# A change to a kernel

A Trainium2 kernel in raw Bass. Each change is traced through the code before it is run; then its result is given, and at the end why.

## The inputs

From the reference program:

~~~python
kernel_name = 'mk_adj_ffn_d1_adj_r2_1af256'
~~~

The reference program's inputs, by name, type and shape:

~~~text
x: float32 [8192, 128]
adj: float32 [8192, 8192]
L0_gnn_gcn_w: float32 [128, 128]
L0_gnn_gcn_b: float32 [128]
L0_gnn_ln_g: float32 [128]
L0_gnn_ln_b: float32 [128]
L0_gnn_w_in: float32 [128, 512]
L0_gnn_conv_w: float32 [256, 4]
L0_gnn_conv_b: float32 [256]
L0_gnn_w_xp: float32 [256, 40]
L0_gnn_w_dt: float32 [8, 256]
L0_gnn_b_dt: float32 [256]
L0_gnn_A_log: float32 [256, 16]
L0_gnn_D_skip: float32 [256]
L0_gnn_w_out: float32 [256, 128]
L0_ffn_W1: float32 [128, 512]
L0_ffn_b1: float32 [512]
L0_ffn_Wg: float32 [512, 8]
L0_ffn_bg: float32 [8]
L0_ffn_Wd: float32 [8, 512, 128]
L0_ffn_bd: float32 [8, 128]
~~~

## The kernel

This version passes the check below. Parts that the changes do not touch are left out, as marked.

~~~python
from contextlib import ExitStack
import concourse.bass as bass
from concourse import mybir
P = 128
T = 512
SLOTS = 16
GROUP = 2
RING = 4
BC_RING = 4
EPS = 1e-5
TAPS = 4
EXPERTS = 8
PICKS = 4
FLUSH = 5
REC = 2 * P + 2
OUT_SLOTS = (0, 10, 11, 12)
EVEN = (2,) * SLOTS
SHARE = (3, 3, 2, 3, 2, 2, 2, 1, 2, 2, 0, 3, 2, 3, 0, 2)
MAIN = {-2: EVEN, -1: (0, 1, 1, 0, 0, 1, 0, 0, 5, 1, 0, 1, 1, 1, 1, 0),
        0: (0, 0, 0, 0, 0, 0, 0, 3, 2, 2, 3, 2, 2, 3, 3, 3),
        1: (0, 0, 0, 2, 2, 2, 2, 2, 2, 2, 2, 2, 2, 2, 2, 2),
        2: (0, 0, 2, 2, 2, 2, 2, 2, 2, 2, 2, 2, 2, 2, 2, 2),
        3: (0, 3, 2, 2, 2, 2, 2, 2, 2, 2, 2, 2, 2, 2, 2, 3)}
LEAD = {0: (4, 3, 3, 3, 3, 3), 1: (4, 3, 2), 2: (3, 3), 3: (4,)}
FRONT = {0: (7, 7, 7, 7, 8, 8, 9, 10, 11, 12, 12, 13, 14, 15, 15, 15),
# ... lines 26 to 28 left out
ALU = mybir.AluOpType
ACT = mybir.ActivationFunctionType
# ... lines 31 to 34 left out
AX = mybir.AxisListType.X
BASE = 1 << 20
EXP_LN_SET = "natural_log_exp_and_others"
COLS = {}
# ... lines 39 to 43 left out
NCOLS = _at
def gnn_mamba_moe(nc, x_rows, x_cols, adj, vecs, consts, sel, gcn_w, w_in, w_xp, w_dt, w_out, W1, Wg, Wd, bd, out):
    J = x_rows.shape[1]
    N = x_cols.shape[1]
    TILES = N // T
    GROUPS = J // GROUP
    BLOCKS = T // P
    BATCHES = TILES - 4
    SPACE = EXPERTS * 2048
    assert TILES % 2 == 0 and TILES >= 6 and GROUPS % RING == 0 and GROUP * GROUPS == J
    with ExitStack() as ctx:
        def sb(name, shape, dt=F32):
            return ctx.enter_context(nc.sbuf_tensor(name, shape, dt))
        def bank(name, n=1):
            return ctx.enter_context(nc.psum_tensor(name, [P, n, T], F32))
# ... lines 59 to 85 left out
        bc_dram = nc.dram_tensor("bc_dram", (2, SLOTS, 2, T), F32)
# ... lines 87 to 94 left out
        H = sb("H", [P, 4, T])
# ... lines 96 to 105 left out
        bins = nc.dram_tensor("bins", (SPACE + EXPERTS * P, REC), F32)
        wd_rows = nc.dram_tensor("wd_rows", (EXPERTS, P, 4 * P + P // 2), F32)
        bd_parts = sb("bd_parts", [EXPERTS, 3, P], BF16)
        rec = sb("rec", [P, 2, BLOCKS, REC])
        xn_rows, x1_rows = rec[:, :, :, 0:P], rec[:, :, :, P:2 * P]
# ... lines 111 to 132 left out
        out_at = sb("out_at", [P, 2, PICKS], U32)
        got = sb("got", [P, 2, PICKS, REC])
# ... lines 135 to 137 left out
        o_sb = sb("o_sb", [P, 2, PICKS, P])
        late_ = nodes[:].rearrange("p j d -> p (j d)")
        def carve(first, n):
            return late_[:, first:first + n]
# ... lines 142 to 156 left out
        ps_e = bank("ps_e", 2)
        x_flat = x_rows.rearrange("p j c -> (p j) c")
        def vec(name, j=0, n=1):
            first = COLS[name][0] + j
            return vec_sb[:, first:first + n]
        def scratch(e, n):
            return (hidden, h_c)[e].rearrange("p a b n -> p (a b n)")[:, 0:n * P].rearrange("p (j d) -> p j d", d=P)
        def h_bank(k):
            return (ps_e[:, 0], ps_e[:, 1], ps_y[:, 0], ps_f[:, 1])[k]
        def lane_of(f):
            return ((front_a, H3, ps_f), (bt_sb, H2, ps_e))[f % 2]
        def rows_of(f):
            return (got[:, 0], got[:, 1], got_late[:, 0], got_late[:, 1], got[:, 0])[f]
        def experts_of(f):
            return (wd_ring[:, 0], wd_ring[:, 1], wd_late, wd_ring[:, 0], wd_ring[:, 1])[f]
        def dense_bank(n):
            return (ps_adj[:, 0], inject[:, 0], inject[:, 1], ps_y[:, 0])[n]
        def over_halves(ap):
            return ap.unsqueeze(1).broadcast_to([P, 2, T])
        def over_experts(ap):
            return ap.unsqueeze(2).broadcast_to([P, BLOCKS, EXPERTS])
        def over_picks(ap):
            return ap.unsqueeze(2).broadcast_to([P, EXPERTS, PICKS])
        def over_turns(ap):
            return ap.rearrange("p e m -> p (e m)").unsqueeze(1).broadcast_to([P, PICKS, EXPERTS * PICKS])
        def cells(ap):
            return ap.rearrange("p b c -> p (b c)")
        def over_blocks(ap):
            return ap.unsqueeze(1).broadcast_to([P, BLOCKS, EXPERTS])
        PER = {}
        def sem(name, per=1):
            s = ctx.enter_context(nc.semaphore(name))
            PER[name] = per
            return s
# ... lines 191 to 207 left out
        rows_ready, low_ready, rows_out = sem("rows_ready"), sem("low_ready"), sem("rows_out", 16)
        bc_in = [sem(f"bc_in{k}", 16 * SLOTS // BC_RING) for k in range(BC_RING)]
        dt_done, abs_ready, relu_ready, exp_ready, soft_ready, dt_ready, dtu_ready = (
            sem("dt_done", 2), sem("abs_ready", 2), sem("relu_ready", 2), sem("exp_ready", 2), sem("soft_ready", 2),
            sem("dt_ready"), sem("dtu_ready"))
        decay_ready, inject_ready, scan_ready = (
            sem("decay_ready", SLOTS), sem("inject_ready", SLOTS), sem("scan_ready", SLOTS))
        hc_ready, state_ready, y_step = sem("hc_ready", SLOTS), sem("state_ready", SLOTS), sem("y_step", SLOTS)
        y_ready, wout_done, x_in, x1_ready = sem("y_ready"), sem("wout_done"), sem("x_in", 16), sem("x1_ready")
        stat_step = sem("stat_step", 2 * BLOCKS + 1)
        mean_step, shift_ready = sem("mean_step", 3), sem("shift_ready")
        ln2_ready, rstd2_ready, xn_ready = sem("ln2_ready"), sem("rstd2_ready"), sem("xn_ready", BLOCKS)
        id_step = sem("id_step")
        xt_done, xt_ready = sem("xt_done"), sem("xt_ready")
        h_done, h_ready, logit_done = sem("h_done", 4), sem("h_ready", 4), sem("logit_done")
        gate_step, expo_ready, rank_done = sem("gate_step", 7), sem("expo_ready"), sem("rank_done")
        dest_step, scat_in = sem("dest_step", 5), sem("scat_in", 16 * BLOCKS)
        ctrl_step, flush_step = sem("ctrl_step", 10), sem("flush_step", 15)
        row_in, wd_in, out_in = ([sem(f"{n}{r}", 8 * PICKS) for r in range(2)] for n in ("row_in", "wd_in", "out_in"))
        bt_done, bt_ready = sem("bt_done"), sem("bt_ready")
        bh_done, bh_ready, by_done = sem("bh_done", 4), sem("bh_ready", 4), sem("by_done", PICKS)
        o_ready = sem("o_ready", PICKS + 1)
        row_late, wd_late_in = [sem(f"row_late{f}") for f in range(FLUSH)], [sem(f"wd_late{f}") for f in range(FLUSH)]
        dense_in, coef_ready, coef_t_done, coef_t_ready = (
            sem("dense_in"), sem("coef_ready"), sem("coef_t_done"), sem("coef_t_ready"))
        base_done, unit_done, sum_step, last_out = sem("base_done"), sem("unit_done"), sem("sum_step"), sem("last_out")
        class Count:
            def __init__(self, eng, i):
                self.eng, self.i = eng, i
            def value(self, s, d, n):
                v = (self.i + d) * PER[s.name] + n
                return v if v > 0 else None
            def landed(self, pair, d, r):
                self.wait(pair[r], d, 16 * PICKS - 8 * PICKS * r)
            def wait(self, s, d, n):
                v = self.value(s, d, n)
                if v is not None:
                    self.eng.wait_ge(s, v)
        def stages(i):
            live = lambda k: 0 <= k < TILES
            return dict(adjacency=live(i + 2), front=live(i + 1), mamba=live(i), ffn=live(i - 1), scatter=live(i - 2),
                        batch=0 <= i - 4 < BATCHES, late=0 <= i - 5 < BATCHES)
        def bodies(eng, body):
            for i in range(-2, TILES):
                body(i, i % 2, **stages(i))
        def by_scalar(i):
            return 5 <= i < TILES - 1
        def by_vector(eng, i):
            return Count(eng, i if i < 5 else i - (TILES - 6))
        def groups_at(i, s):
            found, tile = [], i + 1
            for table in (LEAD, MAIN):
                counts = table.get(i, () if table is LEAD else SHARE)
                if 0 <= tile < TILES and counts:
                    first = GROUPS - sum(counts) if table is LEAD else 0
                    at = first + sum(counts[:s])
                    found += [(tile, g) for g in range(at, at + (counts[s] if s < len(counts) else 0))]
                tile += 1
            return found
        def next_state(s, mamba, front):
            if s + 1 < SLOTS:
                return ((0, s + 1),) if mamba else ()
            return ((1, 0),) if front else ()
        block = ctx.enter_context(nc.Block())
        @block.sync
        def _(sp):
            def small_weights():
                sp.wait_ge(pad_ready, 1)
                for dst, src in ((vec_sb[:], vecs), (const_sb[:], consts), (gcn_sb[:], gcn_w), (win_sb[:], w_in),
                                 (wxp_sb[:], w_xp), (wdt_sb[:], w_dt[0:40]), (wout_sb[:], w_out), (w1_sb[:], W1), (wg_sb[:, :, 0:EXPERTS], Wg),
                                 (H[0:EXPERTS, 0, 0:P], bd[0:EXPERTS, 0])):
                    sp.dma_start(dst, src).then_inc(weights_in, 16)
            def expert_row(e):
                sp.dma_start(wd_rows.ap()[e, :, 0:4 * P].rearrange("p (k c) -> p k c", k=4), Wd[:, :, e]
                             ).then_inc(table_in, 16)
                sp.dma_start(wd_rows.ap()[e, :, 4 * P:], bd[0:1, 1, 0:P // 2].broadcast_to([P, P // 2])
                             ).then_inc(table_in, 16)
            def fill_first_blocks():
                sp.dma_start(bins.ap()[0:EXPERTS * P].rearrange("(p n) c -> p (n c)", p=P),
                             nodes[:].rearrange("p j d -> p (j d)")[:, 0:EXPERTS * REC]).then_inc(zero_in, 16)
            def fill_behind_tails():
                sp.wait_ge(tail_step, 2)
                for e in range(EXPERTS):
                    first = sp.value_load(tail_at[0:1, e:e + 1], min_val=0, max_val=SPACE - 1)
                    sp.dma_start(bins.ap()[bass.ds(first, P, EXPERTS)], spare).then_inc(swept, 16)
            def load_rows(dst, slot, done):
                for j in range(PICKS):
                    first = sp.value_load(row_at[0:1, slot, j:j + 1], min_val=0, max_val=SPACE - EXPERTS * (P - 1) - 1)
                    sp.dma_start(dst[:, j], bins.ap()[bass.ds(first, P, EXPERTS)]).then_inc(done, 16)
            def load_experts(dst, slot, done):
                for j in range(PICKS):
                    e = sp.value_load(owner[0:1, slot, j:j + 1], min_val=0, max_val=EXPERTS - 1)
                    sp.dma_start(dst[:, j], wd_rows.ap()[bass.ds(e, 1)].rearrange("a p n -> p (a n)")
                                 ).then_inc(done, 16)
            def body(i, p, adjacency, front, mamba, ffn, scatter, batch, late):
                c = Count(sp, i)
                q = 1 - p
                if i == TILES - 2:
                    sp.wait_ge(adj_used, GROUPS * TILES)
                    sp.dma_start(wd_dense, Wd).then_inc(dense_in, 16)
                    sp.dma_start(bd_cells, bd[0:BLOCKS * EXPERTS].rearrange("p b c -> p (b c)")).then_inc(dense_in, 16)
                for s in range(SLOTS):
                    for tile, g in groups_at(i, s):
                        dma = sp.dma_start(ring[:, g % RING], adj[tile, g])
                        used = tile * GROUPS + g - RING + 1
                        if used > 0:
                            dma.wait_op(adj_used, used, "sem-ge")
                        dma.then_inc(ring_in[g % RING], 16)
                        if (tile, g) == (0, RING - 1):
                            small_weights()
                    if i == 1 and s == 0:
                        fill_first_blocks()
                    if i == 3 and s % 2 == 0:
                        expert_row(s // 2)
                    if s == 0 and i == 4:
                        sp.wait_ge(table_in, 16 * 2 * EXPERTS)
                        sp.wait_ge(part_step, 6)
                        sp.dma_start(wd_rows.ap()[:, 0:3, 4 * P:],
                                     bd_parts[:].bitcast(F32)).then_inc(part_in, 16)
                    if s == 9 and batch:
                        sp.wait_ge(zero_in, 16)
                        c.wait(ctrl_step, -4, 10)
                        c.wait(scat_in, -2, 16 * BLOCKS)
                        c.wait(o_ready, -6, PICKS + 1)
                        load_rows(got[:, p], p, row_in[p])
                    if s == 10 and batch:
                        sp.wait_ge(part_in, 16)
                        c.wait(by_done, -6, PICKS)
                        load_experts(wd_ring[:, p], p, wd_in[p])
                    if s == 13 and i == TILES - 1:
                        fill_behind_tails()
                        c.wait(scat_in, -1, 16 * BLOCKS)
                        sp.wait_ge(swept, 16 * EXPERTS)
                        late_rows(0)
                        c.wait(o_ready, -4, PICKS + 1)
                        late_rows(1)
                        late_experts(0, -2)
                        late_experts(1, -2)
                        late_rows(2)
                        late_experts(2, None)
                    if s == (8 if ffn and not front else SLOTS - 1) and mamba:
                        used = c.value(x1_ready, 0, 0)
                        dma = sp.dma_start(x_tile[:], x_flat[i * T:(i + 1) * T, :].rearrange("(b p) c -> p b c", p=P))
                        if used is not None:
                            dma.wait_op(x1_ready, used, "sem-ge")
                        dma.then_inc(x_in, 16)
            def late_rows(f):
                sp.wait_ge(flush_step, 15 * f + 15)
                load_rows(rows_of(f), 2 + f, row_late[f])
            def late_experts(f, d):
                if d is not None:
                    Count(sp, BATCHES + f).wait(by_done, d, PICKS)
                load_experts(experts_of(f), 2 + f, wd_late_in[f])
            bodies(sp, body)
            late_rows(3)
            late_experts(3, -3)
            sp.wait_ge(o_ready, (BATCHES + 1) * (PICKS + 1))
            late_rows(4)
            late_experts(4, -3)
            sp.wait_ge(sum_step, 1 + 9 * BLOCKS)
            sp.dma_start(out[(TILES - 1) * T:, :].rearrange("(b p) c -> p b c", p=P), sums).then_inc(last_out, 16)
            for r in range(2):
                sp.wait_ge(out_in[r], 16 * PICKS * ((BATCHES + FLUSH + 1 - r) // 2))
            sp.wait_ge(last_out, 16)
        @block.gpsimd
        def _(pool):
            def constant(dst, pattern, base, lanes):
                nc.gpsimd.iota(dst, pattern, base=base, channel_multiplier=lanes,
                               allow_small_or_imprecise_dtypes=True).then_inc(start_c, 1)
            constant(lane[:], [[0, 1]], 0, 1)
            constant(need[:], [[0, 1]], BASE + EXPERTS, EXPERTS)
            constant(offset[:], [[0, EXPERTS], [EXPERTS * P, PICKS]], 0, 0)
            constant(head[:], [[1, EXPERTS]], 0, 0)
            constant(bt_sb[:, 0:P], [[1, P]], 0, 0)
            for q in range(2):
                constant(id_col[:, q], [[P, BLOCKS]], q * T - 2 * T, 1)
            def scatter_rows(q, b):
                nc.gpsimd.indirect_dma_start(
                    out=bins.ap(), out_offset=bass.IndirectOffsetOnAxis(ap=dest[:, b:b + 1], axis=0),
                    in_=rec[:, q, b], in_offset=None).then_inc(scat_in, 16)
            def scatter_out(r, j):
                nc.gpsimd.indirect_dma_start(
                    out=out, out_offset=bass.IndirectOffsetOnAxis(ap=out_at[:, r, j:j + 1], axis=0),
                    in_=o_sb[:, r, j], in_offset=None, bounds_check=N - 1, oob_is_err=False).then_inc(out_in[r], 16)
            def body(i, p, adjacency, front, mamba, ffn, scatter, batch, late):
                c = Count(pool, i)
                q = 1 - p
                fast = ffn and not front
                out_slots = (0, 3, 4, 5) if fast else OUT_SLOTS
                for s in range(SLOTS):
                    if late and s in out_slots:
                        c.wait(o_ready, -5, PICKS + 1)
                    if scatter and s == 1:
                        if i == 2:
                            pool.wait_ge(zero_in, 16)
                        c.wait(dest_step, -2, 5)
                        c.wait(xn_ready, -2, BLOCKS)
                        c.wait(id_step, -2, 1)
                    if fast and s in (6, 7):
                        c.wait(dest_step, -1, 5)
                        c.wait(xn_ready, -1, BLOCKS)
                        c.wait(id_step, -1, 1)
                        for b in (2 * s - 12, 2 * s - 11):
                            scatter_rows(q, b)
                    if mamba:
                        c.wait(scan_ready, 0, s + 1)
                        for d, t in next_state(s, mamba, front):
                            c.wait(inject_ready, d, t + 1)
                        c.wait(y_step, 0, s - 1)
                        nc.gpsimd.tensor_tensor(h_c[:, s % 2], hidden[:, s % 2],
                                                over_halves(bc_ring[:, s % BC_RING, 1]), ALU.mult
                                                ).then_inc(hc_ready, 1)
                    if late and s in out_slots:
                        scatter_out(q, out_slots.index(s))
                    if scatter and s in ((1, 2) if fast else (1, 2, 3, 4)):
                        for b in (2 * s - 2, 2 * s - 1) if fast else (s - 1,):
                            scatter_rows(p, b)
                    if fast and s in (10, 11):
                        c.wait(o_ready, -4, PICKS + 1)
                        for j in (2 * s - 20, 2 * s - 19):
                            scatter_out(p, j)
            bodies(pool, body)
            def store_rows(f):
                k = BATCHES + f
                Count(pool, k).wait(o_ready, 0, PICKS + 1)
                for j in range(PICKS):
                    scatter_out(k % 2, j)
            for f in range(FLUSH):
                store_rows(f)
        @block.scalar
        def _(act):
            part = J // 8
            for e in range(8):
                rows = slice(e * part, (e + 1) * part)
                act.dma_start(nodes[:, rows], x_rows[:, rows]).then_inc(node_in[e], 16)
            act.preload_act_table_set(EXP_LN_SET)
            for e in range(9):
                if e < 8:
                    act.wait_ge(node_cen, e + 1)
                    if e >= 2:
                        act.wait_ge(node_var, e - 1)
                    nc.scalar.activation(scratch(e % 2, part), nodes[:, e * part:(e + 1) * part],
                                         ACT.Square).then_inc(node_sq, 1)
                if e:
                    act.wait_ge(node_var, e)
                    rstd = row_rstd[:, (e - 1) * part:e * part]
                    nc.scalar.activation(rstd, rstd, ACT.Ln, bias=eps_col[:, 0:1], scale=1.0 / P).then_inc(node_ln, 1)
                    act.wait_ge(node_ln, e)
                    nc.scalar.activation(rstd, rstd, ACT.Exp, scale=-0.5).then_inc(node_rstd, 1)
            act.wait_ge(weights_in, 16 * 10)
            nc.scalar.activation(negA[:].rearrange("p a b -> p (a b)"), vec("A_log", 0, 32), ACT.Exp
# ... lines 459 to 463 left out
            def row_stats(i, q):
                c, own = Count(act, i), Count(act, i - 5)
                c.wait(x1_ready, -1, 1)
                c.wait(scat_in, -3, 16 * BLOCKS)
                for b in range(BLOCKS):
# ... lines 469 to 481 left out
                c.wait(ln2_ready, -1, 1)
                nc.scalar.activation(rstd2[:], rstd2[:], ACT.Exp, scale=-0.5).then_inc(rstd2_ready, 1)
            def logit_columns(c, front):
                c.wait(part_logits, -1, 1)
                if front:
                    c.wait(hn_ready, 1, 1)
                nc.scalar.activation(front_b[:], ps_y[:, 0], ACT.Identity, bias=bg_col[:, 0:1]).then_inc(cols_ready, 1)
            def body(i, p, adjacency, front, mamba, ffn, scatter, batch, late):
                c = Count(act, i)
# ... lines 491 to 493 left out
                def keep_state(s):
                    for d, t, live in ((0, s - 1, mamba), (-1, SLOTS - 1, ffn)):
                        if live and (t >= 0 if d == 0 else s == 0):
                            c.wait(scan_ready, d, t + 1)
                            nc.scalar.copy(state[:, :, t:t + 1], hidden[:, t % 2, :, T - 1:T]).then_inc(state_ready, 1)
                def exp_decay(s):
                    for d, t in next_state(s, mamba, front):
                        c.wait(dt_ready, d, 1)
                        c.wait(scan_ready, d, t - 1)
                        for h in range(2):
                            exp = nc.scalar.activation(decay[:, t % 2, h], dt_sb[:, p if d == 0 else q, h], ACT.Exp,
                                                       scale=negA[:, h, t:t + 1])
                        exp.then_inc(decay_ready, 1)
                def fetch_rows(s):
                    for d, t in ((0, s + 2), (1, s + 2 - SLOTS)):
                        if (mamba if d == 0 else front) and 0 <= t < SLOTS:
                            if t == 0:
                                c.wait(rows_out, d, 16)
                            c.wait(hc_ready, d, t - BC_RING + 1)
                            act.dma_start(bc_ring[:, t % BC_RING],
                                          bc_dram.ap()[p if d == 0 else q, t:t + 1].broadcast_to([P, 2, T])
                                          ).then_inc(bc_in[t % BC_RING], 16)
                for s in range(SLOTS):
# ... lines 517 to 533 left out
                    if front and s == f[3]:
                        c.wait(var_done, 1, 1)
                        nc.scalar.activation(front_b[:], ps_f[:, 1], ACT.Ln, bias=eps_col[:, 0:1]).then_inc(ln_ready, 1)
                        c.wait(ln_ready, 1, 1)
                        nc.scalar.activation(front_b[:], front_b[:], ACT.Exp, scale=-0.5).then_inc(rstd_ready, 1)
                    if by_scalar(i) and s == 4:
                        exp_decay(s)
                        row_stats(i, q)
                    if ffn and not by_scalar(i) and s == (2 if fast else 4):
# ... lines 543 to 545 left out
                        c.wait(ln2_ready, -1, 1)
                        nc.scalar.activation(rstd2[:], rstd2[:], ACT.Exp, scale=-0.5).then_inc(rstd2_ready, 1)
                    if ffn and s == (2 if fast else 5):
                        if by_scalar(i):
# ... lines 550 to 552 left out
                        for b in range(BLOCKS):
                            nc.scalar.activation(xn_rows[:, q, b], x1_rows[:, q, b], ACT.Identity,
                                                 bias=shift[:, b:b + 1], scale=rstd2[:, b:b + 1]).then_inc(xn_ready, 1)
                    if ffn and s == (3 if fast else 6):
                        c.wait(xt_done, -1, 1)
# ... lines 558 to 595 left out
                    if front and s == f[9]:
# ... lines 597 to 601 left out
                        c.wait(rows_ready, 1, 1)
                        act.dma_start(bc_dram.ap()[q].rearrange("s h n -> h s n"), rows_sb[:]).then_inc(rows_out, 16)
                    if ffn and fast and s == 5:
                        logit_columns(c, front)
                    if batch and s == (5 if fast else 10):
                        c.wait(bt_done, -4, 1)
                        c.wait(bh_done, -5, 4)
                        nc.scalar.copy(bt_sb[:], ps_e[:, 0]).then_inc(bt_ready, 1)
                    if front and s == f[11]:
                        c.wait(wout_done, 0, 0)
# ... lines 612 to 619 left out
                    if front and s == f[12]:
                        for h in range(2):
                            c.wait(abs_ready, 1, h + 1)
                            nc.scalar.activation(soft[:, h], soft[:, h], ACT.Exp, scale=-1.0).then_inc(exp_ready, 1)
                        for h in range(2):
                            c.wait(exp_ready, 1, h + 1)
                            nc.scalar.activation(soft[:, h], soft[:, h], ACT.Ln, bias=1.0).then_inc(soft_ready, 1)
                    if ffn and s == (6 if fast else 13):
                        c.wait(gate_step, -1, 2)
                        nc.scalar.activation(expo[:], logit[:], ACT.Exp).then_inc(expo_ready, 1)
                    if batch and s in ((6, 7) if fast else (11, 13)):
                        if s == (6 if fast else 11):
                            c.wait(by_done, -5, PICKS)
                        for k in (0, 1) if s in (6, 11) else (2, 3):
                            c.wait(bh_done, -4, k + 1)
                            nc.scalar.activation(H2[:, k], ps_e[:, 1 - k % 2], ACT.Gelu, bias=vec("b1", k)
                                                 ).then_inc(bh_ready, 1)
                        act.preload_act_table_set(EXP_LN_SET)
                    if not ahead and not middle and not (by_scalar(i) and s == 4):
                        exp_decay(s)
                    if ffn and not fast and s == 10:
                        logit_columns(c, front)
                    if fast and s == 9:
                        columns(0)
                    if fast and s == 10:
                        gelu(0, (0, 1))
                        act.preload_act_table_set(EXP_LN_SET)
                    if fast and s == 11:
                        columns(1)
                        gelu(0, (2, 3))
                        act.preload_act_table_set(EXP_LN_SET)
                    if fast and s in (12, 13):
                        gelu(1, (0, 1) if s == 12 else (2, 3))
                        act.preload_act_table_set(EXP_LN_SET)
                    if fast and s == 15:
                        columns(2)
                        gelu(2, (0, 1))
                        gelu(2, (2, 3))
            def columns(f):
                c = Count(act, BATCHES + f)
                cols, _, bank = lane_of(f)
                c.wait(bt_done, 0, 1)
                c.wait(bh_done, -2, 4)
                nc.scalar.copy(cols[:], bank[:, 0]).then_inc(bt_ready, 1)
            def gelu(f, ks):
                c = Count(act, BATCHES + f)
                _, hid, bank = lane_of(f)
                c.wait(by_done, -2, PICKS)
                for k in ks:
                    c.wait(bh_done, 0, k + 1)
                    nc.scalar.activation(hid[:, k], bank[:, 1 - k % 2], ACT.Gelu, bias=vec("b1", k)
                                         ).then_inc(bh_ready, 1)
            bodies(act, body)
            c = Count(act, TILES)
            by_vector(act, TILES).wait(stat_step, -1, 2 * BLOCKS)
            nc.scalar.activation(rstd2[:], moments[:, :, 1], ACT.Ln, bias=eps_col[:, 0:1]).then_inc(ln2_ready, 1)
            c.wait(ln2_ready, -1, 1)
            nc.scalar.activation(rstd2[:], rstd2[:], ACT.Exp, scale=-0.5).then_inc(rstd2_ready, 1)
            by_vector(act, TILES).wait(stat_step, -1, 2 * BLOCKS + 1)
            for b in range(BLOCKS):
                nc.scalar.activation(xn_rows[:, 1, b], x1_rows[:, 1, b], ACT.Identity,
                                     bias=shift[:, b:b + 1], scale=rstd2[:, b:b + 1]).then_inc(xn_ready, 1)
            c.wait(xt_done, -1, 1)
            nc.scalar.copy(xn_cols, ps_y[:, 0]).then_inc(xt_ready, 1)
# ... lines 684 to 698 left out
        def _(dve):
# ... lines 700 to 706 left out
            nc.vector.tensor_copy(tail[:], head[:]).then_inc(start_v, 1)
            nc.vector.tensor_scalar(head[:], head[:], -1.0, float(BASE), ALU.mult, ALU.add).then_inc(start_v, 1)
            part = J // 8
            def rows(ap, e):
                return ap[:, e * part:(e + 1) * part].unsqueeze(2).broadcast_to([P, part, P])
            for e in range(10):
                if e < 8:
# ... lines 714 to 717 left out
                    nc.vector.scalar_tensor_tensor(out=block_, in0=rows(row_sum, e), scalar=-1.0 / P, in1=block_,
                                                   op0=ALU.mult, op1=ALU.add).then_inc(node_cen, 1)
                if 1 <= e < 9:
                    dve.wait_ge(node_sq, e)
# ... lines 722 to 746 left out
            def control(c, d, r, flush):
                mark = flush_step if flush else ctrl_step
                def after(n):
                    if flush:
                        dve.wait_ge(flush_step, 15 * d + n)
                    else:
                        c.wait(ctrl_step, d, n)
                least = float(BASE + EXPERTS * (1 if flush else P))
                nc.vector.tensor_tensor(cand[:], over_picks(head[:]), offset[:], ALU.subtract).then_inc(mark, 1)
                after(1)
                nc.vector.tensor_tensor(has[:], cand[:], over_picks(tail[:]), ALU.add).then_inc(mark, 1)
                after(2)
                nc.vector.scalar_tensor_tensor(out=key[:], in0=has[:], scalar=least, in1=cand[:],
# ... lines 760 to 762 left out
                after(4)
                nc.vector.tensor_scalar(left[:], key[:], best[:, PICKS - 1:PICKS], None, ALU.is_ge).then_inc(mark, 1)
                nc.vector.tensor_scalar(row_at[:, r], best[:, 0:PICKS], -1.0, float(BASE), ALU.mult, ALU.add
                                        ).then_inc(mark, 1)
# ... lines 767 to 772 left out
                nc.vector.scalar_tensor_tensor(out=head[:], in0=taken[:], scalar=float(-EXPERTS * P), in1=head[:],
                                               op0=ALU.mult, op1=ALU.add).then_inc(mark, 1)
                nc.vector.tensor_scalar(row_at[:, r], row_at[:, r], SPACE - 1, None, ALU.bitwise_and
                                        ).then_inc(mark, 1)
                if flush:
# ... lines 778 to 786 left out
                    nc.vector.tensor_scalar(absent[:, r - 2], first_f[:], need[:, 0:1], float(1 << 30), ALU.is_lt,
                                            ALU.mult).then_inc(mark, 1)
            def finish(c, d, r, rows, bank, f=None):
                c.landed(out_in, d - 2, r)
                if f is None:
                    nc.vector.tensor_copy(out_at[:, r], rows[:, :, REC - 1]).then_inc(o_ready, 1)
                else:
                    nc.vector.tensor_tensor(out_at[:, r], rows[:, :, REC - 1], absent[:, f], ALU.max
                                            ).then_inc(o_ready, 1)
                c.wait(by_done, d, PICKS)
                for j in range(PICKS):
                    nc.vector.scalar_tensor_tensor(out=o_sb[:, r, j], in0=bank[:, j * P:(j + 1) * P],
                                                   scalar=rows[:, j, 2 * P:2 * P + 1], in1=rows[:, j, P:2 * P],
                                                   op0=ALU.mult, op1=ALU.add).then_inc(o_ready, 1)
            def choose(f):
                dve.wait_ge(flush_step, 15 * f)
                control(None, f, 2 + f, True)
            def finish_late(f):
                dve.wait_ge(row_late[f], 16 * PICKS)
                finish(Count(dve, BATCHES + f), 0, (BATCHES + f) % 2, rows_of(f), lane_of(f)[2][:, 1], f)
            def destinations(c, d):
                c.wait(rank_done, d, 1)
                c.wait(scat_in, d - 1, 16 * BLOCKS)
                counts = ps_y[:, 0, 0:BLOCKS * EXPERTS].rearrange("p (b e) -> p b e", b=BLOCKS)
                nc.vector.tensor_tensor(place[:], counts, over_blocks(tail[:]), ALU.add).then_inc(dest_step, 1)
                c.wait(dest_step, d, 1)
                nc.vector.tensor_tensor(place[:], place[:], pick_bf[:], ALU.mult).then_inc(dest_step, 1)
                c.wait(dest_step, d, 2)
                with nc.allow_low_precision(reason="one whole number and zeros are added"):
                    nc.vector.reduce_sum(dest[:], place[:], AX).then_inc(dest_step, 1)
                c.wait(dest_step, d, 3)
                nc.vector.tensor_scalar(dest[:], dest[:], SPACE - 1, None, ALU.bitwise_and
                                        ).then_inc(dest_step, 1)
                nc.vector.tensor_tensor(tail[:], ps_y[:, 0, BLOCKS * EXPERTS:(BLOCKS + 1) * EXPERTS], tail[:],
                                        ALU.add).then_inc(dest_step, 1)
            def residual(c, q):
                c.wait(wout_done, -1, 1)
                c.wait(x_in, -1, 16)
                c.wait(scat_in, -3, 16 * BLOCKS)
                nc.vector.tensor_tensor(x1_rows[:, q], ps_y[:, 0].rearrange("p (b c) -> p b c", b=BLOCKS),
                                        x_tile[:], ALU.add).then_inc(x1_ready, 1)
                if by_scalar(c.i):
                    nc.vector.tensor_scalar_add(id_col[:, q], id_col[:, q], float(2 * T)).then_inc(id_step, 1)
                    return
                c.wait(x1_ready, -1, 1)
                for b in range(BLOCKS):
                    nc.vector.bn_stats(stats[:, b], x1_rows[:, q, b]).then_inc(stat_step, 1)
                by_vector(dve, c.i).wait(stat_step, -1, BLOCKS)
                nc.vector.tensor_scalar_add(id_col[:, q], id_col[:, q], float(2 * T)).then_inc(id_step, 1)
                for b in range(BLOCKS):
                    nc.vector.bn_aggr(moments[:, b], stats[:, b]).then_inc(stat_step, 1)
            def norm_shift(c):
                c.wait(rstd2_ready, -1, 1)
                c.wait(xn_ready, -2, BLOCKS)
                if by_scalar(c.i):
                    nc.vector.tensor_tensor(shift[:], neg_mean[:], rstd2[:], ALU.mult).then_inc(shift_ready, 1)
                    return
                nc.vector.scalar_tensor_tensor(out=shift[:], in0=moments[:, :, 0], scalar=-1.0, in1=rstd2[:],
                                               op0=ALU.mult, op1=ALU.mult).then_inc(stat_step, 1)
            def gated(c, q):
                t = SLOTS - 1
                c.wait(hc_ready, -1, t + 1)
                c.wait(y_step, -1, t)
                nc.vector.tensor_tensor(y_sum[:], y_sum[:], h_c[:, t % 2], ALU.add).then_inc(y_step, 1)
                c.wait(y_step, -1, SLOTS)
                nc.vector.tensor_tensor(y_gated[:], y_sum[:], z_sb[:, q], ALU.mult).then_inc(y_ready, 1)
            def logits_below_max(c):
                c.wait(logit_done, -1, 1)
                c.wait(gate_step, -1, 0)
                sums_of = ps_y[:, 0, 0:BLOCKS * EXPERTS].rearrange("p (b e) -> p b e", b=BLOCKS)
                nc.vector.reduce_max(top[:, 0], sums_of, AX).then_inc(gate_step, 1)
                c.wait(gate_step, -1, 1)
                nc.vector.tensor_tensor(logit[:], sums_of, over_experts(top[:, 0]), ALU.subtract
                                        ).then_inc(gate_step, 1)
# ... lines 861 to 875 left out
            def body(i, p, adjacency, front, mamba, ffn, scatter, batch, late):
# ... lines 877 to 880 left out
                for s in range(SLOTS):
# ... lines 882 to 910 left out
                    if front and s == f[13]:
                        c.wait(soft_ready, 1, 2)
                        c.wait(relu_ready, 1, 2)
                        nc.vector.tensor_tensor(dt_sb[:, q], dt_sb[:, q], soft[:], ALU.add).then_inc(dt_ready, 1)
                    if ffn and s == 0:
                        gated(c, q)
                    if mamba and s == 1:
# ... lines 918 to 920 left out
                        for h in range(2):
                            step = nc.vector.scalar_tensor_tensor(
                                out=y_sum[:, h], in0=u_sb[:, h], scalar=vec("D", h), in1=h_c[:, 0, h],
                                op0=ALU.mult, op1=ALU.add)
                        step.then_inc(y_step, 1)
                    if mamba and s > 1:
                        c.wait(hc_ready, 0, s)
                        c.wait(y_step, 0, s - 1)
                        nc.vector.tensor_tensor(y_sum[:], y_sum[:], h_c[:, (s - 1) % 2], ALU.add).then_inc(y_step, 1)
                    if front and s == f[7]:
                        for k in range(1, TAPS):
                            for h in range(2):
# ... lines 933 to 936 left out
                                nc.vector.scalar_tensor_tensor(
                                    out=u_sb[:, h], in0=conv_in[:, h, k:k + T], scalar=vec("conv_w", TAPS * h + k),
                                    in1=u_sb[:, h], op0=ALU.mult, op1=ALU.add).then_inc(conv_step, 1)
                    if fast and s == 1 or by_scalar(i) and s == 4:
                        norm_shift(c)
                    if ffn and s == (5 if fast else 12):
                        logits_below_max(c)
                    if ffn and not fast and s == 14:
                        probability(c, q)
                    if fast and s == 6:
                        destinations(c, -1)
                        c.wait(dest_step, -1, 5)
                        nc.vector.tensor_copy(tail_at[:], tail[:]).then_inc(tail_step, 1)
                        c.wait(ctrl_step, -4, 10)
                        dve.wait_ge(tail_step, 1)
                        nc.vector.tensor_scalar(tail_at[:], tail_at[:], SPACE - 1, None, ALU.bitwise_and
                                                ).then_inc(tail_step, 1)
                        choose(0)
                    if fast and s == 8:
                        choose(1)
                    if fast and s == 13:
                        finish_late(0)
                    if fast and s == 11:
                        choose(2)
                    if batch and s == (9 if fast else 15):
                        c.landed(row_in, -4, p)
                        finish(c, -4, p, got[:, p], ps_e[:, 1])
                    if front and s == f[15]:
                        c.wait(inject_ready, 0, SLOTS)
                        c.wait(dt_ready, 1, 1)
                        c.wait(u_ready, 1, 1)
                        nc.vector.tensor_tensor(dtu_sb[:], dt_sb[:, q], u_sb[:], ALU.mult
                                                ).then_inc(dtu_ready, 1)
                    for d, t in next_state(s, mamba, front):
                        c.wait(dtu_ready, d, 1)
                        c.wait(bc_in[t % BC_RING], d, 16 * (t // BC_RING + 1))
                        c.wait(scan_ready, d, t)
                        nc.vector.tensor_tensor(inject[:], dtu_sb[:], over_halves(bc_ring[:, t % BC_RING, 0]),
                                                ALU.mult).then_inc(inject_ready, 1)
            bodies(dve, body)
            def combine(u):
                b, half = u // 2, u % 2
                dve.wait_ge(unit_done, u + 1)
                for n in range(4):
                    e = 4 * half + n
                    at = 1 + 9 * b + e
                    dve.wait_ge(sum_step, max(at - 1, 1))
                    src, w = dense_bank(u % 3)[:, n * P:(n + 1) * P], coef[:, b, e:e + 1]
                    if e == 1:
                        step = nc.vector.tensor_scalar_mul(odd_sum, src, w)
                    else:
                        acc = odd_sum if e % 2 else sums[:, b]
                        step = nc.vector.scalar_tensor_tensor(out=acc, in0=src, scalar=w, in1=acc,
                                                              op0=ALU.mult, op1=ALU.add)
                    step.then_inc(sum_step, 1)
                if half:
                    dve.wait_ge(sum_step, 1 + 9 * b + 8)
                    nc.vector.tensor_tensor(sums[:, b], sums[:, b], odd_sum, ALU.add).then_inc(sum_step, 1)
            c = Count(dve, TILES)
            gated(c, 1)
            finish_late(1)
# ... lines 998 to 1016 left out
        def _(pe):
            def product(dst, pairs):
                for n, (stationary, moving) in enumerate(pairs):
                    last = nc.tensor.matmul(dst, stationary, moving, start=(n == 0), stop=(n == len(pairs) - 1))
                return last
            def bias_product():
                pe.wait_ge(weights_in, 16 * 10)
                for k in range(4):
                    last = nc.tensor.matmul(ps_y[:, 0, k:k + 1], win_sb[:, k], vec("ln_b"), start=True, stop=True)
                last.then_inc(start_p, 1)
            def transpose(rows, bank):
                for j in range(PICKS):
                    last = nc.tensor.transpose(bank[:, j * P:(j + 1) * P], rows[:, j, 0:P], ident)
                last.then_inc(bt_done, 1)
            def experts(hid, weights, bank):
                for j in range(PICKS):
                    product(bank[:, j * P:(j + 1) * P],
                            [(hid[:, k, j * P:(j + 1) * P], weights[:, j, k * P:(k + 1) * P]) for k in range(4)]
                            + [(ones[:], weights[:, j, 4 * P:].bitcast(BF16))]).then_inc(by_done, 1)
            def rank():
                flat = cells(pick_bf[:])
                n = BLOCKS * EXPERTS
                nc.tensor.matmul(ps_y[:, 0, 0:n], tri[:], flat, start=True, stop=False)
                for b in range(1, BLOCKS):
                    nc.tensor.matmul(ps_y[:, 0, b * EXPERTS:n], ones[:], flat[:, 0:n - b * EXPERTS],
                                     start=False, stop=(b == BLOCKS - 1))
                product(ps_y[:, 0, n:n + EXPERTS], [(ones[:], pick_bf[:, b]) for b in range(BLOCKS)]
                        ).then_inc(rank_done, 1)
            def residual_product():
                for b in range(BLOCKS):
                    last = product(ps_y[:, 0, b * P:(b + 1) * P],
                                   [(y_gated[:, h, b * P:(b + 1) * P], wout_sb[:, h]) for h in range(2)])
                last.then_inc(wout_done, 1)
            def token_columns(q):
                for b in range(BLOCKS):
                    last = nc.tensor.transpose(ps_y[:, 0, b * P:(b + 1) * P], xn_rows[:, q, b], ident)
                last.then_inc(xt_done, 1)
            def logit_parts():
                for k in range(4):
                    last = product(ps_y[P // 4 * k:P // 4 * (k + 1), 0], [(wg_sb[:, k], H[:, k])])
                last.then_inc(part_logits, 1)
            def logits():
                for b in range(BLOCKS):
                    last = product(ps_y[:, 0, b * EXPERTS:(b + 1) * EXPERTS],
                                   [(front_b[:, b * P:(b + 1) * P], fold[:])])
                last.then_inc(logit_done, 1)
            def logit_parts_of(c):
                c.wait(h_ready, -1, 4)
                logit_parts()
            def body(i, p, adjacency, front, mamba, ffn, scatter, batch, late):
                c = Count(pe, i)
                q = 1 - p
                fast = ffn and not front
                f = FRONT.get(i, range(SLOTS))
                for s in range(SLOTS):
# ... lines 1072 to 1115 left out
                    if ffn and s == (4 if fast else 7):
                        c.wait(xt_ready, -1, 1)
                        c.wait(bh_ready, -5, 4)
                        c.wait(o_ready, -5, PICKS + 1)
                        for k in range(4):
                            if k == 3:
# ... lines 1122 to 1146 left out
                    if batch and s in ((6, 7) if fast else (10, 12)):
                        first = s in (6, 10)
                        if first:
                            c.wait(bt_ready, -4, 1)
                            c.wait(o_ready, -5, PICKS + 1)
                        for k in (0, 1) if first else (2, 3):
                            if not first:
                                c.wait(bh_ready, -4, k - 1)
                            product(ps_e[:, 1 - k % 2], [(w1_sb[:, k], bt_sb[:])]).then_inc(bh_done, 1)
                    if fast and s == 6:
                        c.wait(gate_step, -1, 7)
# ... lines 1158 to 1178 left out
            def columns(f):
                c = Count(pe, BATCHES + f)
                pe.wait_ge(row_late[f], 16 * PICKS)
                c.wait(bh_ready, -2, 4)
                c.wait(o_ready, -2, PICKS + 1)
                transpose(rows_of(f), lane_of(f)[2][:, 0])
            def hidden_units(f, ks):
                c = Count(pe, BATCHES + f)
                cols, _, bank = lane_of(f)
                c.wait(bt_ready, 0, 1)
                for k in ks:
                    if k > 1:
                        c.wait(bh_ready, 0, k - 1)
                    product(bank[:, 1 - k % 2], [(w1_sb[:, k], cols[:])]).then_inc(bh_done, 1)
            def expert(f):
                Count(pe, BATCHES + f).wait(bh_ready, 0, 4)
                pe.wait_ge(wd_late_in[f], 16 * PICKS)
                experts(lane_of(f)[1], experts_of(f), lane_of(f)[2][:, 1])
            def unit(u):
                b, half = u // 2, u % 2
                if u >= 3:
                    v = u - 3
                    pe.wait_ge(sum_step, 1 + 9 * (v // 2) + 4 * (v % 2) + 4)
                product(dense_bank(u % 3), [(H[:, k, b * P:(b + 1) * P],
                                             wd_dense[:, k, 4 * half:4 * half + 4].rearrange("p e c -> p (e c)"))
                                            for k in range(4)]).then_inc(unit_done, 1)
# ... lines 1205 to 1239 left out
def kernel(**inputs):
# ... lines 1241 to 1246 left out
    N, D = x.shape
    J = N // P
    def halves(v):
        return v.reshape(2, P, -1).transpose(1, 0, 2)
# ... lines 1251 to 1263 left out
    sel = np.tile(np.eye(32), (3, 1)).astype(ml_dtypes.bfloat16)
# ... lines 1265 to 1286 left out
    args = [nc.dram_tensor(k, v.shape, mybir.dt.from_np(v.dtype), kind="ExternalInput").ap()
            for k, v in arrays.items()]
    out = nc.dram_tensor("out", (N, D), F32, kind="ExternalOutput").ap()
# ... lines 1290 to 1293 left out
~~~

## The check

Each version is built for the chip and then run in the instruction-level simulator with its race detector on. The run must end, and the outputs must be finite and agree with the reference within bounds. A version can fail by a data race, a semaphore race, a deadlock, NaN or inf, wrong values, a read of memory that it has not written, or a refusal by the build. The simulator fills memory that was never written with NaN and refuses most reads of bytes that still belong to an earlier tile.

## Change 1, to the kernel above

~~~diff
--- before.py
+++ after.py
@@ -226,7 +226,7 @@
         row_in, wd_in, out_in = ([sem(f"{n}{r}", 8 * PICKS) for r in range(2)] for n in ("row_in", "wd_in", "out_in"))
         bt_done, bt_ready = sem("bt_done"), sem("bt_ready")
         bh_done, bh_ready, by_done = sem("bh_done", 4), sem("bh_ready", 4), sem("by_done", PICKS)
-        o_ready = sem("o_ready", PICKS + 1)
+        o_ready, x1_out = sem("o_ready", PICKS + 1), sem("x1_out", 16)
         row_late, wd_late_in = [sem(f"row_late{f}") for f in range(FLUSH)], [sem(f"wd_late{f}") for f in range(FLUSH)]
         dense_in, coef_ready, coef_t_done, coef_t_ready = (
             sem("dense_in"), sem("coef_ready"), sem("coef_t_done"), sem("coef_t_ready"))
@@ -324,6 +324,10 @@
                         sp.wait_ge(part_step, 6)
                         sp.dma_start(wd_rows.ap()[:, 0:3, 4 * P:],
                                      bd_parts[:].bitcast(F32)).then_inc(part_in, 16)
+                    if s == 6 and ffn:
+                        c.wait(x1_ready, -1, 1)
+                        sp.dma_start(out[(i - 1) * T:i * T, :].rearrange("(b p) c -> p b c", p=P), x1_rows[:, q]
+                                     ).then_inc(x1_out, 16)
                     if s == 9 and batch:
                         sp.wait_ge(zero_in, 16)
                         c.wait(ctrl_step, -4, 10)
@@ -369,6 +373,7 @@
             for r in range(2):
                 sp.wait_ge(out_in[r], 16 * PICKS * ((BATCHES + FLUSH + 1 - r) // 2))
             sp.wait_ge(last_out, 16)
+            sp.wait_ge(x1_out, 16 * (TILES - 1))
         @block.gpsimd
         def _(pool):
             def constant(dst, pattern, base, lanes):
@@ -385,6 +390,10 @@
                 nc.gpsimd.indirect_dma_start(
                     out=bins.ap(), out_offset=bass.IndirectOffsetOnAxis(ap=dest[:, b:b + 1], axis=0),
                     in_=rec[:, q, b], in_offset=None).then_inc(scat_in, 16)
+            def add_to_out(r, j):
+                nc.gpsimd.indirect_dma_start(
+                    out=out, out_offset=bass.IndirectOffsetOnAxis(ap=out_at[:, r, j:j + 1], axis=0),
+                    in_=o_sb[:, r, j], in_offset=None, compute_op=ALU.add).then_inc(out_in[r], 16)
             def scatter_out(r, j):
                 nc.gpsimd.indirect_dma_start(
                     out=out, out_offset=bass.IndirectOffsetOnAxis(ap=out_at[:, r, j:j + 1], axis=0),
@@ -418,12 +427,14 @@
                                                 over_halves(bc_ring[:, s % BC_RING, 1]), ALU.mult
                                                 ).then_inc(hc_ready, 1)
                     if late and s in out_slots:
-                        scatter_out(q, out_slots.index(s))
+                        c.wait(x1_out, -3, 16)
+                        add_to_out(q, out_slots.index(s))
                     if scatter and s in ((1, 2) if fast else (1, 2, 3, 4)):
                         for b in (2 * s - 2, 2 * s - 1) if fast else (s - 1,):
                             scatter_rows(p, b)
                     if fast and s in (10, 11):
                         c.wait(o_ready, -4, PICKS + 1)
+                        c.wait(x1_out, -1, 16)
                         for j in (2 * s - 20, 2 * s - 19):
                             scatter_out(p, j)
             bodies(pool, body)
@@ -639,6 +650,13 @@
                         exp_decay(s)
                     if ffn and not fast and s == 10:
                         logit_columns(c, front)
+                    if batch and not fast and s == 15:
+                        c.landed(row_in, -4, p)
+                        c.landed(out_in, -6, p)
+                        c.wait(by_done, -4, PICKS)
+                        for j in range(PICKS):
+                            nc.scalar.activation(o_sb[:, p, j], ps_e[:, 1, j * P:(j + 1) * P], ACT.Identity,
+                                                 scale=got[:, p, j, 2 * P:2 * P + 1]).then_inc(o_ready, 1)
                     if fast and s == 9:
                         columns(0)
                     if fast and s == 10:
@@ -823,6 +841,7 @@
                 c.wait(wout_done, -1, 1)
                 c.wait(x_in, -1, 16)
                 c.wait(scat_in, -3, 16 * BLOCKS)
+                c.wait(x1_out, -3, 16)
                 nc.vector.tensor_tensor(x1_rows[:, q], ps_y[:, 0].rearrange("p (b c) -> p b c", b=BLOCKS),
                                         x_tile[:], ALU.add).then_inc(x1_ready, 1)
                 if by_scalar(c.i):
@@ -958,9 +977,13 @@
                         finish_late(0)
                     if fast and s == 11:
                         choose(2)
-                    if batch and s == (9 if fast else 15):
+                    if batch and fast and s == 9:
                         c.landed(row_in, -4, p)
                         finish(c, -4, p, got[:, p], ps_e[:, 1])
+                    if batch and not fast and s == 15:
+                        c.landed(row_in, -4, p)
+                        c.landed(out_in, -6, p)
+                        nc.vector.tensor_copy(out_at[:, p], got[:, p, :, REC - 1]).then_inc(o_ready, 1)
                     if front and s == f[15]:
                         c.wait(inject_ready, 0, SLOTS)
                         c.wait(dt_ready, 1, 1)
~~~

### Trace

1. Hunks in order.
 - New semaphore `x1_out`, 16 per tile.
 - SP: at `s == 6 and ffn`, stores `x1_rows[:, q]` to `out` rows of tile i-1 and adds 16 to `x1_out`.
 - SP tail: waits `x1_out` at `16 * (TILES - 1)`.
 - Pool: new `add_to_out`, an indirect DMA with `compute_op=ALU.add` and no bounds check.
 - Pool body: late batches wait `x1_out` (-3) and use `add_to_out`; the fast batch waits `x1_out` (-1) and keeps `scatter_out`.
 - Scalar: at slot 15 of a non-fast batch, four activations read `ps_e[:, 1]` and `got`, write `o_sb[:, p]` and add 4 to `o_ready`.
 - Vector `residual`: new wait on `x1_out` (-3).
 - Vector body: the fast batch keeps `finish`; the others only copy `out_at` and add 1 to `o_ready`.

2. Counts. `value` gives (i+d)*PER+n. The store in body i is for tile i-1, starting at i=1, so tiles 0 to TILES-2 give 16*(TILES-1), which equals the tail wait. `c.wait(x1_out, -3, 16)` is 16*(i-2): none at i=2, 16 at i=3 (tile 0), 32 at i=4 (tiles 0 and 1). The pool's fast wait is 16*i at i=TILES-1, meaning every store. The totals agree.

3. Are the rows of an add already holding x1? A late batch in body i is batch i-5. Its rows were loaded in body i-1 after `c.wait(scat_in, -2, 16 * BLOCKS)`, so its tokens come from tiles up to i-3. The pool wait covers tiles 0 to i-3. In count the add is ordered after its base.

4. Is the missing bounds check, or a repeated row, harmful? In the non-flush `control`, `least = BASE + EXPERTS * P` asks for full blocks. By the waits, batch k sees tiles 0 to k+2 minus 4k blocks, so 1536 pending rows. Eight experts can hold at most 8*127 = 1016 rows in partial blocks, so at least 520 rows, hence five blocks, are full. Four picks therefore exist, with valid ids, each taken once. Part of `control` is left out, but the printed counts support this. Flush batches keep `scatter_out` and `absent`.

5. Are the new operands legal? ScalarE may read PSUM, the output is SBUF, and the scale is a [P,1] operand `got[:, p, j, 2 * P:2 * P + 1]`. Accumulating in a DMA belongs to the GpSimd path, and this one is issued there. The store is SBUF to DRAM with partitions first on the SBUF side. Nothing refuses here.

6. Slot reuse of `o_sb`, `out_at`, `got` and the bank. Scalar waits `row_in` (-4), `out_in` (-6) and `by_done` (-4); Vector waits `row_in` and `out_in`. SP reloads `got[:, p]` after `o_ready` (-6) reaches 5 per batch, and PE waits `o_ready` (-5) before bank 1 is reused. The fifth increment comes from Vector and the other four from Scalar, so a full count needs both.

7. Can the two increments on `o_ready` mix batches? Vector's increment for the next batch comes at slot 15 of body i+1, or at slot 9 if that body is fast. Before it, Vector runs inject operations that wait for `scan_ready` in that body, and the scan needs `decay_ready` from Scalar's body i+1 activations, issued after the four of body i. ScalarE is strict FIFO. The chain keeps batch k's four ahead of batch k+1's one; part of it passes through lines left out (`body`).

8. Can SP stall the others? At s=6 it waits for `x1_ready` of tile i-1. `residual` needs `x_in` from the previous body, the PE product, `scat_in` (-3), and now `x1_out` (-3), whose stores were issued one or more bodies earlier. No edge from the printed lines returns to this SP instruction. The call site of `residual` is left out, so this closes only for what is printed.

9. How many stores can be outstanding on `x1_out`? SP never waits on it before the end. Trace by hand:
 - Body 1, s=6: store of tile 0, after `x1_ready` >= 1.
 - Body 2, s=6: store of tile 1, after `x1_ready` >= 2. `residual` in body 2 has `x1_out` value (2-3)*16+16 = 0, so no wait. Nothing requires tile 0's store to have landed.
 - Body 3: Vector waits `x1_out` >= 16, meaning tile 0, before overwriting `x1_rows[:, 0]`. Stores of tiles 0 and 1 can both be in flight.

10. Does the queue order them? The Trainium skill's DMA page says that completion is not FIFO per issuing engine, that a semaphore counts up to 16 separate engine completions, and that two DMAs in flight sharing one semaphore let the earlier one's wait be met by the later one's increments; it asks for one semaphore per slot in flight. So 16 can be made of, say, 15 from tile 0 and 1 from tile 1. Vector would then write `x1_rows[:, 0]` for tile 2 while tile 0's store still reads it.

11. Does another chain close it? One would be tile 0's landing preceding the issue of tile 1's store. The only printed waits on `x1_out` are in `residual` (-3), the pool (-3 late, -1 fast) and the tail. The first pool wait is in body 5. `x1_ready` only says the rows were computed; `scat_in` (-3) concerns the scatter out of `rec`, which is a different DMA on a different semaphore. Nothing closes it.

12. A middle trip. In body i the store of tile i-1 is issued after `x1_ready`, so after `x1_out` >= 16*(i-2), covering tiles up to i-3. Tile i-2's store may still be outstanding. In body i+1 the wait for 16*(i-1) can be met by both stores. The overlap recurs every body. By contrast `row_in`, `wd_in` and `out_in` are pairs by slot parity, and `scat_in` is chained through `destinations`, which waits `scat_in` of tile d-1 before the next `dest_step`. `x1_out` has neither.

13. Weighing. Values, counts, rows and operand rules hold. The first fault is Vector's `x1_out` >= 16 in body 3, reachable by increments of two unordered stores. This is a property of the order, independent of actual timing, so the race detector should report it. The resulting overwrite of `x1_rows` is a consequence of that same wait. The mixed producers of `o_ready` are a lesser risk. The forecast is a semaphore race.

Verdict before the run: it fails with a semaphore race (chance of passing: 10 in 100).

### Result

The version passed the check. It also gave the right result on a Trainium2 chip.

## Why change 1 passed

A near version failed with a data race:

~~~text
PsumBankConflict: PSUM bank conflict (core 0): Activation READ(ps_e) and the earlier PE WRITE(ps_e) both use PSUM bank 7, partitions 0-31, and nothing orders them: the earlier instruction is PE instruction #662 and engine Activation is only synchronized with PE instructions through #647.
Prior Instruction I-14158 :  PE Matmult out=[dt.float32@ps_e_set+896:[[1024, 128], [1, 128]]] in=[dt.bfloat16@wd_ring_set+4480:[[9216, 128], [1, 128]], dt.bfloat16@ones_set:[[128, 128], [1, 128]]] start_tensor_calc=False stop_tensor_calc=True tile_size=(128, 128) tile_position=(0, 0)  update:S[by_done]++1
[cut]
~~~

From that version to this one:

~~~diff
--- before.py
+++ after.py
@@ -654,6 +654,6 @@
                         c.landed(row_in, -4, p)
                         c.landed(out_in, -6, p)
+                        c.wait(by_done, -4, PICKS)
                         for j in range(PICKS):
-                            c.wait(by_done, -4, j + 1)
                             nc.scalar.activation(o_sb[:, p, j], ps_e[:, 1, j * P:(j + 1) * P], ACT.Identity,
                                                  scale=got[:, p, j, 2 * P:2 * P + 1]).then_inc(o_ready, 1)
~~~

The most fragile place is the new Scalar block, which reads `ps_e[:, 1]` while PE fills the same bank for four picks. One line keeps it right: `c.wait(by_done, -4, PICKS)` before the `for j` loop. PE must finish all four products before Scalar reads any.

The near version waited `by_done` at `j + 1` inside the loop. Its message shows the gap: Activation was synchronized through PE #647, and PE #662 wrote `ps_e_set+896`. That offset is 512 + 384, pick 3 of the second bank. Each pick takes five matmuls, and 662 - 647 = 15 is three picks, so the reader is likely pick 0's. The columns were disjoint, but the bank and partitions were shared. The Trainium skill's PSUM page states that rule: guard by bank and quadrant, not by address. In the kernel before the change, `finish` held the same wait before its loop.

The feared `x1_out` mix is closed too. After tile i-1's store, SP issues the `x_tile` load, also 128 partitions outermost. `residual` waits `c.wait(x_in, -1, 16)` before the `x1_ready` that releases the next store. The DMA page says a semaphore increment lands only after every earlier write of its SDMA engine, so one store has landed before the next is issued. How the simulator models this is not shown.

The trace in hindsight. Step 9 went wrong at "Nothing requires tile 0's store to have landed", and step 11 at "Nothing closes it". Step 11 weighed `x1_out`, `x1_ready` and `scat_in`, but did not follow `x1_ready` back to `x_in`. In body 1 the store of tile 0 is issued at slot 6 and the `x_tile` load of tile 1 at slot 15, on the same SP queue and over the same 16 engines. In body 2 `residual` waits `x_in` at 32 before raising `x1_ready` to 2, which the store of tile 1 awaits. In the last body the load comes at slot 8, still after slot 6. Step 10 cited the shared-semaphore hazard but left out the same page's strong ordering of increments; together with the `x_in` wait before `x1_ready`, it means that its mix of 15 and 1 cannot occur. Step 12's repeating overlap is therefore false, and so is step 13's ranking; the passing version lacks that fault.

Step 6 listed `by_done` without saying that its full count, taken before the loop, is what guards the bank.

To carry over. When a reader of a PSUM bank moves to another engine, check that it waits for every write to that bank, not only for its own columns. Before calling two DMAs on one semaphore concurrent, follow the later DMA's issue condition back through other DMAs on the same queue and engines.
